# A change to a kernel

A Trainium2 kernel in Tile for eight cores. Each change is traced through the code before it is run; then its result is given, and at the end why.

## The inputs

From the reference program:

~~~python
kernel_name = 'mk_adj_resnorm_d2_adj_256_fabafa'
def setup_float32(seed: int = 0):
    np.random.seed(seed)
    _w = jnp.asarray
    def _rec_inputs():
        import jax
        import jax.numpy as jnp
        _gk = jax.random.key(0)
        x = -0.0002928 + 1 * jax.random.normal(jax.random.fold_in(_gk, 1), (16, 1024, 256), jnp.float32)
        _a = jax.random.bernoulli(jax.random.fold_in(_gk, 2), 0.03125, (1024, 1024))
        _a = jnp.logical_or(_a, jnp.swapaxes(_a, -1, -2))
        _a = jnp.logical_or(_a, jnp.eye(1024, dtype=bool))
        _af = _a.astype(jnp.float32)
        _af = _af * jax.random.uniform(jax.random.fold_in(_gk, 3), (1024, 1024), jnp.float32, 0.05, 5.06092)
        adj = _af
        return x, adj
    x, adj = _rec_inputs()
    def _L0_gnn_setup():
        import jax, jax.numpy as jnp
        import numpy as np
        HEADS = 4
        key = jax.random.key(0)
        k1, k2, k3 = jax.random.split(key, 3)
        B, N, C = (16, 1024, 256)
        x = jax.random.normal(k1, (B, N, C), dtype=jnp.float32)
        para = jnp.ones((1, C, 32, 32), dtype=jnp.float32)
        adj = jax.random.normal(k2, (N, N), dtype=jnp.float32)
        kv_w = jax.random.normal(k3, (C, 2 * C), dtype=jnp.float32) * 0.02
        return {'x': x, 'para': para, 'adj': adj, 'kv_w': kv_w}
    _L0_gnn_all = _L0_gnn_setup()
    _L0_gnn_in = {k: v for k, v in _L0_gnn_all.items() if k in ('para', 'kv_w', )}
    del _L0_gnn_all
    def _L1_gnn_setup():
        import jax, jax.numpy as jnp
        import numpy as np
        EPS = 1e-05
        def _batchnorm(x, gamma, beta):
            mu = jnp.mean(x, axis=0)
            var = jnp.var(x, axis=0)
            return (x - mu) * jax.lax.rsqrt(var + EPS) * gamma + beta
        key = jax.random.key(0)
        ks = jax.random.split(key, 4)
        b, n, d, h, o = (32, 2048, 256, 512, 256)
        features = jax.random.normal(ks[0], (b, n, d), dtype=jnp.float32)
        A = jax.random.uniform(ks[1], (n, n), dtype=jnp.float32)
        lim1 = float(np.sqrt(6.0 / (d + h)))
        W1 = jax.random.uniform(ks[2], (h, d), minval=-lim1, maxval=lim1, dtype=jnp.float32)
        b1 = jnp.zeros((h,), jnp.float32)
        lim2 = float(np.sqrt(6.0 / (h + o)))
        W2 = jax.random.uniform(ks[3], (o, h), minval=-lim2, maxval=lim2, dtype=jnp.float32)
        b2 = jnp.zeros((o,), jnp.float32)
        g1 = jnp.ones((h,), jnp.float32)
        be1 = jnp.zeros((h,), jnp.float32)
        g2 = jnp.ones((o,), jnp.float32)
        be2 = jnp.zeros((o,), jnp.float32)
        return {'features': features, 'A': A, 'W1': W1, 'b1': b1, 'g1': g1, 'be1': be1, 'W2': W2, 'b2': b2, 'g2': g2, 'be2': be2}
    _L1_gnn_all = _L1_gnn_setup()
    _L1_gnn_in = {k: v for k, v in _L1_gnn_all.items() if k in ('W1', 'b1', 'g1', 'be1', 'W2', 'b2', 'g2', 'be2', )}
    del _L1_gnn_all
    return {
        "x": x,
        "adj": adj,
        "L0_gnn_para": _L0_gnn_in["para"],
        "L0_gnn_kv_w": _L0_gnn_in["kv_w"],
        "L1_gnn_W1": _L1_gnn_in["W1"],
        "L1_gnn_b1": _L1_gnn_in["b1"],
        "L1_gnn_g1": _L1_gnn_in["g1"],
        "L1_gnn_be1": _L1_gnn_in["be1"],
        "L1_gnn_W2": _L1_gnn_in["W2"],
        "L1_gnn_b2": _L1_gnn_in["b2"],
        "L1_gnn_g2": _L1_gnn_in["g2"],
        "L1_gnn_be2": _L1_gnn_in["be2"],
    }
def setup_inputs():
    return {k: jnp.asarray(v).astype(jnp.bfloat16) for k, v in setup_float32(0).items()}
~~~

## The kernel

This version passes the check below. Parts that the changes do not touch are left out, as marked.

~~~python
from contextlib import ExitStack
import numpy as np
from concourse import dve_ops, mybir
from concourse.kernels.custom_comms.operand import DstId, remote_transfer
from concourse.libnrt import (
    TRN2_NUM_CORES_PER_NODE,
    PhysicalAddress,
    get_dma_mask_from_physical,
    logical_to_physical_core_id,
)
from concourse.masks import make_identity
NODE = TRN2_NUM_CORES_PER_NODE
BF = mybir.dt.bfloat16
F32 = mybir.dt.float32
ACT = mybir.ActivationFunctionType
ALU = mybir.AluOpType
AX = mybir.AxisListType
B = 2
N = 1024
C = 256
T = 8
H = 4
HD = 64
HID = 512
EPS = 1e-5
FMAX = 3.4028234e38
# ... lines 27 to 32 stand in the diff
    nc = tc.nc
    out = outs[0]
# ... lines 35 to 49 stand in the diff
        nc.vector.memset(eps_t[:], EPS)
        x1 = keep.tile([128, B, T, C], BF, name="x1")
        W1T = keep.tile([128, 2, HID], BF, name="W1T")
        W2T = keep.tile([128, 4, C], BF, name="W2T")
        g1 = keep.tile([128, 4], BF, name="g1")
        be1 = keep.tile([128, 4], BF, name="be1")
        g2 = keep.tile([128, 2], BF, name="g2")
        be2 = keep.tile([128, 2], BF, name="be2")
        hraw = keep.tile([128, 4, B, N], BF, name="hraw")
        st1 = keep.tile([128, 4, 2 * B, 6], F32, name="st1")
        with tc.sbuf_pool(name="early", bufs=1) as ep, tc.sbuf_pool(name="work", bufs=2) as wp:
            xs = ep.tile([128, B, T, C], BF, name="xs")
            xT = ep.tile([128, B, 2, N], BF, name="xT")
            adj = ep.tile([128, T, N], BF, name="adj")
            AT = ep.tile([128, T, N], BF, name="AT")
            para = ep.tile([128, 2, N], BF, name="para")
            kvw = ep.tile([128, 2, 2 * C], BF, name="kvw")
            kT = ep.tile([128, B, 2, N], BF, name="kT")
            qT = ep.tile([128, B, 2, N], BF, name="qT")
            va = ep.tile([128, B, T, H, HD + 1], BF, name="va")
            att = ep.tile([128, B, T, C], BF, name="att")
# ... lines 71 to 77 stand in the diff
            av = adj_d.rearrange("(t p) m -> p t m", p=128)
            for i in range(4):
                nc.sync.dma_start(out=adj[:, 2 * i : 2 * i + 2, :], in_=av[:, 2 * i : 2 * i + 2, :])
            nc.sync.dma_start_transpose(out=xT[:, 1, :, :], in_=x_d[1, :, :])
            nc.sync.dma_start(
                out=para[:], in_=ins["L0_gnn_para"].rearrange("a (k p) h w -> p (a k) (h w)", p=128)
            )
            nc.sync.dma_start(out=xs[:, 1, :, :], in_=x_d[1, :, :].rearrange("(t p) c -> p t c", p=128))
            for i in range(4):
                nc.sync.dma_start_transpose(
                    out=AT[:, :, i * 256 : (i + 1) * 256], in_=adj_d[i * 256 : (i + 1) * 256, :]
                )
            nc.sync.dma_start_transpose(out=W1T[:], in_=ins["L1_gnn_W1"][:, :])
            nc.sync.dma_start_transpose(out=W2T[:], in_=ins["L1_gnn_W2"][:, :])
            nc.sync.dma_start(out=g1[:], in_=ins["L1_gnn_g1"].rearrange("(k p) -> p k", p=128))
            nc.sync.dma_start(out=be1[:], in_=ins["L1_gnn_be1"].rearrange("(k p) -> p k", p=128))
            nc.sync.dma_start(out=g2[:], in_=ins["L1_gnn_g2"].rearrange("(k p) -> p k", p=128))
# ... lines 95 to 102 stand in the diff
            nc.gpsimd.memset(warm, 0.0)
            mhalf = ep.tile([128, T], F32, name="mhalf")
            nc.vector.memset(mhalf[:], -0.5)
            ones_f = ep.tile([128, 128], F32, name="ones_f")
            nc.gpsimd.memset(ones_f[:], 1.0)
# ... lines 108 to 120 stand in the diff
                    for k in range(2):
                        mm(
                            pc[:, t : t + 1], xT[:, b, k, t * 128 : (t + 1) * 128], invc[:, 0:1],
                            t == 0 and k == 0, t == T - 1 and k == 1,
                        )
                nc.vector.tensor_copy(cn[:, b, :], pc[:, 0:T])
                nc.vector.tensor_scalar(out=ncn[:, b, :], in0=pc[:, 0:T], scalar1=neg, scalar2=None, op0=ALU.mult)
            def q_evac(b, ct, hf, ps_ap):
                sl = slice(hf * 512, (hf + 1) * 512)
                nc.vector.custom_op(
                    dve_ops.TENSOR_MUL_SAT, out=qT[:, b, ct, sl], in0=ps_ap, in1=para[:, ct, sl], s0=FMAX, s1=0.0
                )
            def kT_mm(ps_ap, b, hp, hf):
                for k in range(2):
                    mm(ps_ap, kvw[:, k, hp * 128 : (hp + 1) * 128], xT[:, b, k, hf * 512 : (hf + 1) * 512], k == 0, k == 1)
            def v_piece(b, t2):
                ps = misc((128, 2, C))
                for i in range(2):
                    for k in range(2):
                        mm(
                            ps[:, i, :], xT[:, b, k, (2 * t2 + i) * 128 : (2 * t2 + i + 1) * 128],
                            kvw[:, k, C : 2 * C], i == 0 and k == 0, i == 1 and k == 1,
                        )
                nc.vector.tensor_copy(
                    va[:, b, 2 * t2 : 2 * t2 + 2, :, 0:HD], ps[:].rearrange("p t (h d) -> p t h d", h=H)
                )
            def kT_piece(b, hp, hf):
# ... lines 148 to 187 stand in the diff
                )
            deg = ep.tile([128, T], F32, name="deg")
            dinv = ep.tile([128, T], F32, name="dinv")
            dg = ep.tile([128, T], F32, name="dg")
            rsum = ep.tile([128, T], F32, name="rsum")
            def rowsums():
                for t in range(T):
                    junk = wp.tile([128, 128], BF, name="junk")
                    nc.vector.scalar_tensor_tensor(
                        out=junk[:], in0=adj[:, t, t * 128 : (t + 1) * 128], scalar=1.0, in1=ident[:],
                        op0=ALU.mult, op1=ALU.mult, accum_out=dg[:, t : t + 1],
                    )
                for t in range(T):
                    blk = AT[:, t, t * 128 : (t + 1) * 128]
                    nc.gpsimd.tensor_tensor(out=blk, in0=blk, in1=ident[:], op=ALU.add)
            def degrees():
                pd = misc()
                for t in range(T):
                    for k in range(T):
                        mm(pd[:, t : t + 1], adj[:, k, t * 128 : (t + 1) * 128], onec[:], t == 0 and k == 0, False)
                    for k in range(T):
                        mm(pd[:, t : t + 1], AT[:, k, t * 128 : (t + 1) * 128], onec[:], False, t == T - 1 and k == T - 1)
                    yield 400
                nc.vector.tensor_tensor(out=deg[:], in0=pd[:, 0:T], in1=dg[:], op=ALU.subtract)
                nc.gpsimd.tensor_tensor(out=dinv[:], in0=deg[:], in1=mhalf[:], op=ALU.pow)
            def drows():
                for hf in range(2):
                    pr = misc()
                    for i in range(4):
                        t = hf * 4 + i
                        dd = wp.tile([128, 128], F32, name="dd")
                        nc.vector.tensor_scalar(
                            out=dd[:], in0=ident[:], scalar1=dinv[:, t : t + 1], scalar2=None, op0=ALU.mult
                        )
                        mm(pr[:, i * 128 : (i + 1) * 128], ones_f[:], dd[:], i == 0, i == 3)
                        yield 250
                    nc.vector.tensor_copy(drow[:, hf * 512 : (hf + 1) * 512], pr[:])
            def g1_piece(ct, hf):
                ps = misc()
                for t in range(T):
                    mm(ps[:], xs[:, 1, t, ct * 128 : (ct + 1) * 128], W[1, t][:, hf * 512 : (hf + 1) * 512], t == 0, t == T - 1)
                    if t % 2 == 1:
                        yield 432
                q_evac(1, ct, hf, ps[:])
            def agg_mm(ps_ap, b, dt, nh, m0, m1):
                for mt in range(m0, m1):
                    mm(
                        ps_ap, fs[:, b, mt, dt * 128 : (dt + 1) * 128], AT[:, mt, nh * 512 : (nh + 1) * 512],
                        mt == 0, mt == T - 1,
                    )
            def agg_evac(b, dt, nh, ps_ap):
                sl = slice(nh * 512, (nh + 1) * 512)
                nc.vector.tensor_tensor(out=aggT[:, b, dt, sl], in0=ps_ap, in1=drow[:, sl], op=ALU.mult)
            def agg_piece(b, dt, nh):
                ps = misc()
                for m in range(0, T, 2):
                    agg_mm(ps[:], b, dt, nh, m, m + 2)
                    yield 432
                agg_evac(b, dt, nh, ps[:])
            def h_mm(ps_ap, b, ht, nh):
                for k in range(2):
                    mm(ps_ap, W1T[:, k, ht * 128 : (ht + 1) * 128], aggT[:, b, k, nh * 512 : (nh + 1) * 512], k == 0, k == 1)
            def h_piece(b, ht, nh):
                ps = misc()
                h_mm(ps[:], b, ht, nh)
# ... lines 253 to 417 stand in the diff
                    bg.pop(0)
                astack.close()
                ps8 = pstack.enter_context(tc.psum_pool(name="ps8", bufs=8))
# ... lines 421 to 433 stand in the diff
                        agg_evac(1, dt, nh, ag[dt, nh][:])
                for nh in range(2):
                    for ht in range(4):
                        ps = bank()
                        h_mm(ps[:], 1, ht, nh)
                        nc.vector.bn_stats(st1[:, ht, 2 + nh, :], ps[:])
                        nc.scalar.copy(out=hraw[:, ht, 1, nh * 512 : (nh + 1) * 512], in_=ps[:])
        def keep_warm(n, src):
            ps = bank()
            for i in range(n):
                nc.tensor.matmul(ps[:], lhsT=ident[:], rhs=src, start=i == 0, stop=i == n - 1)
        def exchange(st, nt, name):
            trip = keep.tile([128, nt, 3], F32, name=f"trip{name}")
            mv = keep.tile([128, nt, 2], F32, name=f"mv{name}")
            nc.gpsimd.memset(trip[:], float(B * N))
            for i in range(nt):
                nc.vector.bn_aggr(mv[:, i, :], st[:, i, :, :])
            nc.vector.tensor_copy(trip[:, :, 1], mv[:, :, 0])
            nc.vector.tensor_scalar(out=trip[:, :, 2], in0=mv[:, :, 1], scalar1=float(B * N), scalar2=None, op0=ALU.mult)
            slots = keep.tile([128, 8, nt, 3], F32, name=f"slots{name}")
            with tc.collective(replica_groups=[list(range(8))], shared_outs=[slots[:]], sems=1) as cc:
                inc = cc.remote_dma_broadcast_einops(
                    slots[:].rearrange("p r n k -> p r (n k)"), trip[:].rearrange("p n k -> p (n k)"),
                    remote_sem=cc.sems[0], repeat="R p f -> S p R f",
                )
                cc.wait_inc(cc.sems[0], inc, acquire=[slots[:]])
            gm = keep.tile([128, nt, 2], F32, name=f"gm{name}")
            for i in range(nt):
                nc.vector.bn_aggr(gm[:, i, :], slots[:, :, i, :])
            return gm
        def scale_shift(gm, g, be, nt, name):
            sd = keep.tile([128, nt], F32, name=f"sd{name}")
            nc.scalar.activation(out=sd[:], in_=gm[:, :, 1], func=ACT.Sqrt, bias=eps_t[:, 0:1])
            nc.vector.reciprocal(sd[:], sd[:])
            s = keep.tile([128, nt], F32, name=f"s{name}")
            tn = keep.tile([128, nt], F32, name=f"t{name}")
            nc.vector.tensor_tensor(out=s[:], in0=sd[:], in1=g[:], op=ALU.mult)
            nc.vector.tensor_tensor(out=tn[:], in0=gm[:, :, 0], in1=s[:], op=ALU.mult)
            nc.vector.tensor_tensor(out=tn[:], in0=tn[:], in1=be[:], op=ALU.subtract)
            return s, tn
        keep_warm(WARM1, x1[:, 0, 0:2, :].rearrange("p t c -> p (t c)"))
        gm1 = exchange(st1[:], 4, "a")
        s1, tn1 = scale_shift(gm1, g1, be1, 4, "a")
        with tc.sbuf_pool(name="late", bufs=1) as lp, tc.sbuf_pool(name="lw", bufs=4) as lw:
            npc = len(PIECES)
            off = [sum(PIECES[:i]) for i in range(npc)]
            near = [lp.tile([128, 3, PIECES[i], C], BF, name=f"near{i}") for i in range(npc)]
            far = [lp.tile([128, 4, PIECES[i], C], BF, name=f"far{i}") for i in range(npc)]
            hr = lp.tile([128, 4, B, N], BF, name="hr")
            oraw = lp.tile([128, 2, B * N], BF, name="oraw")
            yT = lp.tile([128, 2, B * N], BF, name="yT")
            fin = [lp.tile([128, PIECES[i], C], BF, name=f"fin{i}") for i in range(npc)]
# ... lines 486 to 489 left out
            nc.vector.tensor_scalar(out=t1[:], in0=tn1[:], scalar1=-1.0, scalar2=None, op0=ALU.mult)
            def relu_chunk(ch):
                sl = slice(ch * 512, (ch + 1) * 512)
                for ht in range(4):
                    if ht == 3:
                        nc.scalar.activation(
                            out=hrv[:, ht, sl], in_=hv[:, ht, sl], func=ACT.Relu, scale=s1[:, ht : ht + 1],
                            bias=t1[:, ht : ht + 1],
                        )
                    else:
                        nc.vector.tensor_scalar(
                            out=hrv[:, ht, sl], in0=hv[:, ht, sl], scalar1=s1[:, ht : ht + 1],
                            scalar2=tn1[:, ht : ht + 1], op0=ALU.mult, op1=ALU.max,
                        )
            relu_chunk(0)
            for ch in range(4):
                sl = slice(ch * 512, (ch + 1) * 512)
                if ch < 3:
                    relu_chunk(ch + 1)
                for ot in range(2):
                    ps = bank()
                    for k in range(4):
                        nc.tensor.matmul(
                            ps[:], lhsT=W2T[:, k, ot * 128 : (ot + 1) * 128], rhs=hrv[:, k, sl],
                            start=(k == 0), stop=(k == 3),
                        )
                    nc.vector.bn_stats(st2[:, ot, ch, :], ps[:])
                    nc.scalar.copy(out=oraw[:, ot, sl], in_=ps[:])
            gm2 = exchange(st2[:], 2, "b")
            s2, tn2 = scale_shift(gm2, g2, be2, 2, "b")
            x1v = x1[:].rearrange("p b t c -> p (b t) c")
            with tc.collective(
                replica_groups=[list(range(8))], shared_outs=[p[:] for p in near + far], sems=2 * npc
            ) as cc:
                for pc in range(npc):
                    sl = slice(off[pc] * 128, (off[pc] + PIECES[pc]) * 128)
                    for ot in range(2):
                        nc.vector.tensor_scalar(
                            out=yT[:, ot, sl], in0=oraw[:, ot, sl], scalar1=s2[:, ot : ot + 1],
                            scalar2=tn2[:, ot : ot + 1], op0=ALU.mult, op1=ALU.subtract,
                        )
                    for q in range(PIECES[pc] // 2):
                        ps2 = bank((128, 2, C))
                        s6 = lw.tile([128, 2, 6], F32, name="s6l")
                        mv = lw.tile([128, 2, 2], F32, name="mvl")
# ... lines 535 to 546 left out
                        for i in range(2):
                            nc.vector.bn_stats(s6[:, i, :], ps2[:, i, :])
                        for i in range(2):
                            nc.vector.bn_aggr(mv[:, i, :], s6[:, i, :])
                        sd = lw.tile([128, 2], F32, name="sdl")
                        nm = lw.tile([128, 2], F32, name="nml")
                        nc.scalar.activation(out=sd[:], in_=mv[:, :, 1], func=ACT.Sqrt, bias=eps_t[:, 0:1])
                        nc.vector.reciprocal(sd[:], sd[:])
                        nc.vector.scalar_tensor_tensor(
                            out=nm[:], in0=mv[:, :, 0], scalar=-1.0, in1=sd[:], op0=ALU.mult, op1=ALU.mult
                        )
                        for i in range(2):
                            nc.scalar.activation(
                                out=fin[pc][:, 2 * q + i, :], in_=ps2[:, i, :], func=ACT.Identity,
                                scale=sd[:, i : i + 1], bias=nm[:, i : i + 1],
                            )
                for arm in tc.SwitchCoreId([mybir.EngineType.Pool], n=2 * NODE):
                    lg = arm.logical % NODE
                    rank = lg % 8
                    if rank == 0:
                        cc.wait_entry_barrier(synchronizes=[])
                        for i in range(npc):
# ... lines 569 to 571 left out
                    dst = logical_to_physical_core_id(lg - rank, arm.node_id_4, trn_type="TRN2")
                    mask = get_dma_mask_from_physical(arm.pa.phys, dst)
                    pa = PhysicalAddress.from_phys(dst)
                    for i in range(npc):
                        cc.remote_dma_fused(
                            [
                                remote_transfer(
                                    dst_ids=[DstId(rid=pa.rid, pnc=pa.pnc)], dma_engine_mask=mask,
                                    remote_sem=cc.sems[2 * i + rank // 4].sem, src=fin[i][:],
                                    dst=near[i][:, rank - 1, :, :] if rank < 4 else far[i][:, rank - 4, :, :],
                                )
                            ]
                        )
            pid = nc.sync.partition_id()
            ov = out.rearrange("(r b) (t p) c -> p r (b t) c", p=128, r=8)
            def put(i, ranks):
                for r in ranks:
# ... lines 589 to 598 stand in the diff
    dst = logical_to_physical_core_id(lg0, arm.node_id_4, trn_type="TRN2")
    total = 0
    for r in ranks:
        src = logical_to_physical_core_id(lg0 + r, arm.node_id_4, trn_type="TRN2")
        total += bin(get_dma_mask_from_physical(src, dst)).count("1")
    return total
~~~

## The check

Each version is built for the chip and then run in the instruction-level simulator with its race detector on. The run must end, and the outputs must be finite and agree with the reference within bounds. A version can fail by a data race, a semaphore race, a deadlock, NaN or inf, wrong values, a read of memory that it has not written, or a refusal by the build. The simulator fills memory that was never written with NaN and refuses most reads of bytes that still belong to an earlier tile. Tile gives a tile its slot at its first write; tiles of one tag take their slots in the order in which the code first writes them, while other ready work may be reordered; a deadlock over slots is found when the kernel is built.

## Change 1, to the kernel above

~~~diff
--- before.py
+++ after.py
@@ -27,6 +27,7 @@
 SM_SCALE = 1.0 * (1.0 + 1e-6) / (np.sqrt(HD) + 1e-6)
 PIECES = (2, 2, 4, 4, 4)
 WARM1 = 12
+BUDGET = 520
 def input_shard_spec():
     return {"x": (("core_a", "core_b", "hbm"), None, None)}
 def kernel(tc, ins, outs):
@@ -35,15 +36,15 @@
     x_d, adj_d = ins["x"], ins["adj"]
     ET = mybir.EngineType
     with tc.sbuf_pool(name="keep", bufs=1) as keep, ExitStack() as pstack, ExitStack() as astack:
-        psx = astack.enter_context(tc.psum_pool(name="psx", bufs=2))
+        psx = astack.enter_context(tc.psum_pool(name="psx", bufs=3))
         pso = astack.enter_context(tc.psum_pool(name="pso", bufs=1))
-        psm = astack.enter_context(tc.psum_pool(name="psm", bufs=2))
+        psm = astack.enter_context(tc.psum_pool(name="psm", bufs=1))
         def misc(shape=(128, 512), dt=F32):
             return psm.tile(list(shape), dt, name="misc")
         def xtile():
             return psx.tile([128, 2, 512], F32, name="X")
-        def otile():
-            return pso.tile([128, 2, 4, 128], F32, name="O")
+        def otile(shape=(128, 512)):
+            return pso.tile(list(shape), F32, name="O")
         ident = keep.tile([128, 128], BF, name="ident")
         make_identity(nc, ident[:])
         eps_t = keep.tile([128, 1], F32, name="eps_t")
@@ -71,7 +72,7 @@
             fs = ep.tile([128, B, T, C], BF, name="fs")
             aggT = ep.tile([128, B, 2, N], BF, name="aggT")
             drow = ep.tile([128, N], F32, name="drow")
-            rec = ep.tile([128, B, 2, 2, 2, 4], F32, name="rec")
+            rec = ep.tile([128, B, 4, 2, 2, 2], F32, name="rec")
             nc.sync.dma_start_transpose(out=xT[:, 0, :, :], in_=x_d[0, :, :])
             nc.scalar.dma_start(out=kvw[:], in_=ins["L0_gnn_kv_w"].rearrange("(k p) o -> p k o", p=128))
             nc.scalar.dma_start(out=xs[:, 0, :, :], in_=x_d[0, :, :].rearrange("(t p) c -> p t c", p=128))
@@ -95,8 +96,6 @@
             nc.sync.dma_start(out=be2[:], in_=ins["L1_gnn_be2"].rearrange("(k p) -> p k", p=128))
             invc = ep.tile([128, 128], BF, name="invc")
             nc.vector.memset(invc[:], 1.0 / C)
-            invh = ep.tile([128, 128], BF, name="invh")
-            nc.vector.memset(invh[:], 0.5 / C)
             onec = ep.tile([128, 1], BF, name="onec")
             nc.vector.memset(onec[:], 1.0)
             warm = fs[:, 0, 0:2, :].rearrange("p t c -> p (t c)")
@@ -108,13 +107,13 @@
             nc.gpsimd.memset(va[:, :, :, :, HD : HD + 1], 1.0)
             cn = ep.tile([128, B, T], F32, name="cn")
             ncn = ep.tile([128, B, T], F32, name="ncn")
-            crow, W = {}, {}
+            nc1 = ep.tile([128, T], F32, name="nc1")
+            crow, chalf, W = {}, {}, {}
             def mm(out_ap, lhsT, rhs, start, stop):
                 nc.tensor.matmul(out_ap, lhsT=lhsT, rhs=rhs, start=start, stop=stop)
-            def rowmean(ps, b, w):
-                for hf in range(2):
-                    for k in range(2):
-                        mm(ps[:, hf, :], w[:], xT[:, b, k, hf * 512 : (hf + 1) * 512], k == 0, k == 1)
+            def rowmean(ps_ap, b, hf):
+                for k in range(2):
+                    mm(ps_ap, invc[:], xT[:, b, k, hf * 512 : (hf + 1) * 512], k == 0, k == 1)
             def colmean(b, neg):
                 pc = misc()
                 for t in range(T):
@@ -148,40 +147,47 @@
                 ps = misc()
                 kT_mm(ps[:], b, hp, hf)
                 nc.vector.tensor_copy(kT[:, b, hp, hf * 512 : (hf + 1) * 512], ps[:])
-            def w0_tile(t, abs_on_act):
-                sg = wp.tile([128, N], BF, name="sg")
-                u = wp.tile([128, N], F32, name="u")
+            def u0_abs(t):
+                u = wp.tile([128, N], F32, name="u", bufs=3)
+                nc.scalar.activation(out=u[:], in_=crow0, func=ACT.Abs, bias=ncn[:, 0, t : t + 1])
+                return u, -1.0, 0.0
+            def u0_min(t):
+                u = wp.tile([128, N], F32, name="u", bufs=3)
+                nc.vector.scalar_tensor_tensor(
+                    out=u[:], in0=crow0, scalar=cn[:, 0, t : t + 1], in1=chalf[0][:], op0=ALU.min, op1=ALU.subtract
+                )
+                return u, 2.0, ncn[:, 0, t : t + 1]
+            def w0_sig(u, sc, bias):
+                sg = wp.tile([128, N], BF, name="sg", bufs=3)
+                nc.scalar.activation(out=sg[:], in_=u[:], func=ACT.Sigmoid, scale=sc, bias=bias)
+                return sg
+            def w0_mult(t, sg, eng):
                 W[0, t] = wp.tile([128, N], BF, name="W", bufs=9)
-                if abs_on_act:
-                    nc.scalar.activation(out=u[:], in_=crow[0][:], func=ACT.Abs, bias=ncn[:, 0, t : t + 1])
-                    nc.scalar.activation(out=sg[:], in_=u[:], func=ACT.Sigmoid, scale=-1.0)
-                else:
-                    nc.vector.scalar_tensor_tensor(
-                        out=u[:], in0=crow[0][:], scalar=cn[:, 0, t : t + 1],
-                        in1=chalf0[:].rearrange("p h n -> p (h n)"), op0=ALU.min, op1=ALU.subtract,
-                    )
-                    nc.scalar.activation(out=sg[:], in_=u[:], func=ACT.Sigmoid, scale=2.0, bias=ncn[:, 0, t : t + 1])
-                nc.vector.tensor_tensor(out=W[0, t][:], in0=sg[:], in1=adj[:, t, :], op=ALU.mult)
+                eng.tensor_tensor(out=W[0, t][:], in0=sg[:], in1=adj[:, t, :], op=ALU.mult)
             U1 = {}
-            def u1_tile(t, on_pool):
-                if on_pool:
-                    u = wp.tile([128, N], F32, name="up")
+            def u1_tile(t, how):
+                if how == "pool":
+                    u = wp.tile([128, N], F32, name="up", bufs=1)
                     nc.gpsimd.tensor_scalar(
                         out=u[:], in0=crow[1][:], scalar1=cn[:, 1, t : t + 1], scalar2=2.0, op0=ALU.min, op1=ALU.mult
                     )
                     nc.gpsimd.tensor_tensor(out=u[:], in0=u[:], in1=crow[1][:], op=ALU.subtract)
-                    U1[t] = (u, 0.5)
+                    U1[t] = (u, 0.5, ncn[:, 1, t : t + 1])
+                elif how == "act":
+                    u = wp.tile([128, N], F32, name="u", bufs=3)
+                    nc.scalar.activation(out=u[:], in_=crow[1][:], func=ACT.Abs, bias=nc1[:, t : t + 1])
+                    U1[t] = (u, -0.5, 0.0)
                 else:
-                    u = wp.tile([128, N], F32, name="u")
+                    u = wp.tile([128, N], F32, name="u", bufs=3)
                     nc.vector.scalar_tensor_tensor(
-                        out=u[:], in0=crow[1][:], scalar=cn[:, 1, t : t + 1], in1=chalf1[:],
+                        out=u[:], in0=crow[1][:], scalar=cn[:, 1, t : t + 1], in1=chalf[1][:],
                         op0=ALU.min, op1=ALU.subtract,
                     )
-                    U1[t] = (u, 1.0)
+                    U1[t] = (u, 1.0, ncn[:, 1, t : t + 1])
             def w1_tile(t):
-                u, sc = U1[t]
+                u, sc, bias = U1[t]
                 th = wp.tile([128, N], F32, name="th")
-                nc.scalar.activation(out=th[:], in_=u[:], func=ACT.Tanh, scale=sc, bias=ncn[:, 1, t : t + 1])
+                nc.scalar.activation(out=th[:], in_=u[:], func=ACT.Tanh, scale=sc, bias=bias)
                 W[1, t] = wp.tile([128, N], BF, name="W", bufs=9)
                 nc.vector.scalar_tensor_tensor(
                     out=W[1, t][:], in0=th[:], scalar=1.0, in1=adj[:, t, :], op0=ALU.add, op1=ALU.mult
@@ -253,165 +259,209 @@
                 nc.vector.bn_stats(st1[:, ht, b * 2 + nh, :], ps[:])
                 nc.vector.tensor_copy(hraw[:, ht, b, nh * 512 : (nh + 1) * 512], ps[:])
                 yield 432
-            def ln1(b, nh, last):
-                ts4 = slice(nh * 4, nh * 4 + 4)
-                eng = nc.vector
-                eng.tensor_tensor(out=att[:, b, ts4, :], in0=att[:, b, ts4, :], in1=xs[:, b, ts4, :], op=ALU.add)
-                s6 = wp.tile([128, 4, 6], F32, name="s6")
-                mv = wp.tile([128, 4, 2], F32, name="mv")
-                for i in range(4):
-                    nc.vector.bn_stats(s6[:, i, :], att[:, b, nh * 4 + i, :])
-                for i in range(4):
+            def ln1(b, nq, last):
+                ts2 = slice(nq * 2, nq * 2 + 2)
+                nc.vector.tensor_tensor(out=att[:, b, ts2, :], in0=att[:, b, ts2, :], in1=xs[:, b, ts2, :], op=ALU.add)
+                s6 = wp.tile([128, 2, 6], F32, name="s6")
+                mv = wp.tile([128, 2, 2], F32, name="mv")
+                for i in range(2):
+                    nc.vector.bn_stats(s6[:, i, :], att[:, b, nq * 2 + i, :])
+                for i in range(2):
                     nc.vector.bn_aggr(mv[:, i, :], s6[:, i, :])
-                rs = wp.tile([128, 4], F32, name="rs")
+                rs = wp.tile([128, 2], F32, name="rs")
                 if last:
                     nc.scalar.activation(out=rs[:], in_=mv[:, :, 1], func=ACT.Sqrt, bias=eps_t[:, 0:1])
                     nc.vector.reciprocal(rs[:], rs[:])
                 else:
-                    ve = wp.tile([128, 4], F32, name="ve")
-                    nc.vector.tensor_scalar(out=ve[:], in0=mv[:, :, 1], scalar1=EPS, scalar2=None, op0=ALU.add)
-                    nc.gpsimd.tensor_tensor(out=rs[:], in0=ve[:], in1=mhalf[:, 0:4], op=ALU.pow)
-                rd = wp.tile([128, 4], F32, name="rd")
-                nc.vector.tensor_tensor(out=rd[:], in0=rs[:], in1=dinv[:, ts4], op=ALU.mult)
-                for dst, sc, e in ((fs, rd, nc.vector), (x1, rs, nc.vector if last else nc.gpsimd)):
-                    for i in range(4):
-                        t = nh * 4 + i
+                    ve = wp.tile([128, 2], F32, name="ve")
+                    nc.gpsimd.tensor_scalar(out=ve[:], in0=mv[:, :, 1], scalar1=EPS, scalar2=None, op0=ALU.add)
+                    nc.gpsimd.tensor_tensor(out=rs[:], in0=ve[:], in1=mhalf[:, 0:2], op=ALU.pow)
+                rd = wp.tile([128, 2], F32, name="rd")
+                e0 = nc.vector if last else nc.gpsimd
+                e0.tensor_tensor(out=rd[:], in0=rs[:], in1=dinv[:, ts2], op=ALU.mult)
+                for dst, sc, e in ((fs, rd, nc.vector), (x1, rs, e0)):
+                    for i in range(2):
+                        t = nq * 2 + i
                         e.tensor_scalar(
                             out=dst[:, b, t, :], in0=att[:, b, t, :], scalar1=mv[:, i, 0:1], scalar2=sc[:, i : i + 1],
                             op0=ALU.subtract, op1=ALU.mult,
                         )
-            units = [(b, nh, hp, mt) for b in range(B) for nh in range(2) for hp in range(2) for mt in range(T)]
+            groups = [(b, 2 * h2 + i, hp) for b in range(B) for h2 in range(2) for hp in range(2) for i in range(2)]
+            units = [g + (mp,) for g in groups for mp in range(4)]
             NU = len(units)
             Xs, Ps, Os = {}, {}, {}
             def S(u):
-                b, nh, hp, mt = units[u]
+                b, nq, hp, mp = units[u]
                 Xs[u] = xtile()
-                for j in range(2):
-                    pj = slice(j * 64, (j + 1) * 64)
-                    mm(
-                        Xs[u][:, j, :], kT[pj, b, hp, mt * 128 : (mt + 1) * 128],
-                        qT[pj, b, hp, nh * 512 : (nh + 1) * 512], True, True,
-                    )
+                for i in range(2):
+                    mt = 2 * mp + i
+                    for j in range(2):
+                        pj = slice(j * 64, (j + 1) * 64)
+                        mm(
+                            Xs[u][:, j, i * 256 : (i + 1) * 256], kT[pj, b, hp, mt * 128 : (mt + 1) * 128],
+                            qT[pj, b, hp, nq * 256 : (nq + 1) * 256], True, True,
+                        )
             def EXP(u):
-                Ps[u] = wp.tile([128, 2, 512], BF, name="P", bufs=5)
+                Ps[u] = wp.tile([128, 2, 512], BF, name="P", bufs=6)
                 nc.scalar.activation(
                     out=Ps[u][:], in_=Xs.pop(u)[:], func=ACT.Exp, scale=SM_SCALE * (2.0 if units[u][0] == 0 else 1.0)
                 )
             def PV(u):
-                b, nh, hp, mt = units[u]
-                if mt == 0:
-                    Os[0] = otile()
+                b, nq, hp, mp = units[u]
+                if mp == 0:
+                    Os[0] = otile((128, 2, 2, HD + 1))
                 o, P = Os[0], Ps.pop(u)
-                for j in range(2):
-                    for nt in range(4):
-                        mm(
-                            o[:, j, nt, 0 : HD + 1], P[:, j, nt * 128 : (nt + 1) * 128], va[:, b, mt, 2 * hp + j, :],
-                            mt == 0 and nt == 0, mt == T - 1 and nt == 3,
-                        )
-                if mt == T - 1:
-                    r = rec[:, b, nh, hp, :, :]
+                for i in range(2):
+                    for j in range(2):
+                        for nt in range(2):
+                            mm(
+                                o[:, j, nt, :], P[:, j, i * 256 + nt * 128 : i * 256 + (nt + 1) * 128],
+                                va[:, b, 2 * mp + i, 2 * hp + j, :],
+                                mp == 0 and i == 0 and j == 0 and nt == 0, mp == 3 and i == 1 and j == 1 and nt == 1,
+                            )
+                if mp == 3:
+                    r = rec[:, b, nq, hp, :, :]
                     nc.vector.reciprocal(r, o[:, :, :, HD])
                     nc.vector.tensor_tensor(
-                        out=att[:, b, nh * 4 : nh * 4 + 4, hp * 128 : (hp + 1) * 128].rearrange(
+                        out=att[:, b, nq * 2 : nq * 2 + 2, hp * 128 : (hp + 1) * 128].rearrange(
                             "p t (j d) -> p j t d", j=2
                         ),
-                        in0=o[:, :, :, 0:HD], in1=r.unsqueeze(3).broadcast_to([128, 2, 4, HD]), op=ALU.mult,
+                        in0=o[:, :, :, 0:HD], in1=r.unsqueeze(3).broadcast_to([128, 2, 2, HD]), op=ALU.mult,
                     )
-                    if hp == 1 and (b, nh) != (1, 1):
-                        ln1(b, nh, last=False)
+                    if hp == 1 and (b, nq) != (1, 3):
+                        ln1(b, nq, last=False)
             def once(f, *a):
                 def g():
                     cost = f(*a)
-                    yield cost or 450
+                    yield cost or 526
                 return g()
-            with tc.manual_schedule(engines={ET.PE, ET.Activation}):
+            chalf[0] = wp.tile([128, N], F32, name="chalf", bufs=1)
+            ABS0, POOL0, ORDER0 = (0, 3, 6), (1, 4), (0, 2, 3, 1, 5, 6, 4, 7)
+            with tc.manual_schedule(engines={ET.PE, ET.Activation, ET.DVE}):
                 wps = misc()
                 for i in range(8):
                     mm(wps[:], warm[:, 0:128], warm, i == 0, i == 7)
                 colmean(0, -1.0)
                 c0 = xtile()
-                rowmean(c0, 0, invc)
-                crow[0] = wp.tile([128, N], F32, name="crow")
-                nc.scalar.copy(out=crow[0][:, 0:512], in_=c0[:, 0, :])
-                nc.vector.tensor_copy(crow[0][:, 512:1024], c0[:, 1, :])
-                chalf0 = xtile()
-                rowmean(chalf0, 0, invh)
-                for t in range(T):
-                    w0_tile(t, abs_on_act=t in (0, 3, 6))
-                ko = [xtile() for _ in range(1)]
                 for hf in range(2):
-                    kT_mm(ko[0][:, hf, :], 0, 0, hf)
-                nc.vector.tensor_copy(kT[:, 0, 0, :], ko[0][:].rearrange("p h n -> p (h n)"))
-                gm_ = [misc() for _ in range(2)]
-                go = otile()
-                acc = {(0, 0): gm_[0][:], (0, 1): gm_[1][:]}
+                    rowmean(c0[:, hf, :], 0, hf)
+                crow0 = c0[:].rearrange("p h n -> p (h n)")
+                k0 = xtile()
                 for hf in range(2):
-                    acc[1, hf] = go[:, hf, :, :].rearrange("p a b -> p (a b)")
-                for t in range(T):
+                    kT_mm(k0[:, hf, :], 0, 0, hf)
+                u, sg = {}, {}
+                u[0] = u0_abs(0)
+                nc.vector.tensor_scalar(out=chalf[0][:], in0=crow0, scalar1=0.5, scalar2=None, op0=ALU.mult)
+                u[1] = u0_min(1)
+                sg[0] = w0_sig(*u[0])
+                sg[1] = w0_sig(*u[1])
+                u[2] = u0_min(2)
+                w0_mult(0, sg[0], nc.vector)
+                w0_mult(1, sg[1], nc.gpsimd)
+                sg[2] = w0_sig(*u[2])
+                u[3] = u0_abs(3)
+                u[4] = u0_min(4)
+                nc.vector.tensor_copy(kT[:, 0, 0, :], k0[:].rearrange("p h n -> p (h n)"))
+                w0_mult(2, sg[2], nc.vector)
+                sg[3] = w0_sig(*u[3])
+                sg[4] = w0_sig(*u[4])
+                u[5] = u0_min(5)
+                w0_mult(3, sg[3], nc.vector)
+                w0_mult(4, sg[4], nc.gpsimd)
+                sg[5] = w0_sig(*u[5])
+                u[6] = u0_abs(6)
+                u[7] = u0_min(7)
+                w0_mult(5, sg[5], nc.vector)
+                sg[6] = w0_sig(*u[6])
+                sg[7] = w0_sig(*u[7])
+                w0_mult(6, sg[6], nc.vector)
+                w0_mult(7, sg[7], nc.vector)
+                acc = [xtile() for _ in range(2)]
+                cm1 = [otile(), None]
+                for i, t in enumerate(ORDER0):
                     for ct in range(2):
                         for hf in range(2):
                             mm(
-                                acc[ct, hf], xs[:, 0, t, ct * 128 : (ct + 1) * 128],
-                                W[0, t][:, hf * 512 : (hf + 1) * 512], t == 0, t == T - 1,
+                                acc[ct][:, hf, :], xs[:, 0, t, ct * 128 : (ct + 1) * 128],
+                                W[0, t][:, hf * 512 : (hf + 1) * 512], i == 0, i == T - 1,
                             )
-                    if t == 3:
-                        k1_ = xtile()
+                    if i == 5:
+                        cm1[1] = misc()
                         for hf in range(2):
-                            kT_mm(k1_[:, hf, :], 0, 1, hf)
-                        nc.vector.tensor_copy(kT[:, 0, 1, :], k1_[:].rearrange("p h n -> p (h n)"))
-                    if t == 6:
-                        c1 = xtile()
-                        rowmean(c1, 1, invc)
-                        crow[1] = wp.tile([128, N], F32, name="crow")
-                        nc.scalar.copy(out=crow[1][:], in_=c1[:].rearrange("p h n -> p (h n)"))
-                q_evac(0, 0, 0, acc[0, 0])
-                q_evac(0, 0, 1, acc[0, 1])
-                q_evac(0, 1, 0, acc[1, 0])
-                q_evac(0, 1, 1, acc[1, 1])
+                            rowmean(cm1[hf][:], 1, hf)
+                crow[1] = wp.tile([128, N], F32, name="crow", bufs=1)
+                q_evac(0, 0, 0, acc[0][:, 0, :])
+                q_evac(0, 0, 1, acc[0][:, 1, :])
+                nc.vector.tensor_copy(crow[1][:, 512:1024], cm1[1][:])
+                q_evac(0, 1, 0, acc[1][:, 0, :])
+                q_evac(0, 1, 1, acc[1][:, 1, :])
+                nc.vector.tensor_copy(crow[1][:, 0:512], cm1[0][:])
                 S(0)
                 S(1)
-                colmean(1, -0.5)
-                chalf1 = wp.tile([128, N], F32, name="chalf", bufs=1)
-                nc.vector.tensor_scalar(out=chalf1[:], in0=crow[1][:], scalar1=0.5, scalar2=None, op0=ALU.mult)
-                rowsums()
+            with tc.manual_schedule(engines={ET.PE, ET.Activation}):
                 bg = []
                 for t2 in range(4):
-                    bg.append((0, 2 * t2, once(v_piece, 0, t2)))
-                bg.append((4, 13, degrees()))
+                    bg.append((0, 2 * (t2 // 2), once(v_piece, 0, t2)))
+                def mean1():
+                    colmean(1, -0.5)
+                    nc.vector.tensor_scalar(out=nc1[:], in0=cn[:, 1, :], scalar1=-1.0, scalar2=None, op0=ALU.mult)
+                    chalf[1] = wp.tile([128, N], F32, name="chalf", bufs=1)
+                    nc.vector.tensor_scalar(out=chalf[1][:], in0=crow[1][:], scalar1=0.5, scalar2=None, op0=ALU.mult)
+                bg.append((0, 2, once(mean1)))
+                for hf in range(2):
+                    bg.append((0, 4, once(kT_piece, 0, 1, hf)))
+                bg.append((6, 12, degrees()))
                 for hf in range(2):
                     bg.append((0, 29, once(kT_piece, 1, 0, hf)))
+                bg.append((12, 18, drows()))
                 for t2 in range(4):
                     bg.append((0, 29, once(v_piece, 1, t2)))
                 for hf in range(2):
                     bg.append((10, 29, once(kT_piece, 1, 1, hf)))
-                bg.append((16, 29, drows()))
-                for hf in range(2):
-                    bg.append((22, 29, g1_piece(0, hf)))
-                for hf in range(2):
-                    bg.append((22, 37, g1_piece(1, hf)))
+                bg.append((24, 29, g1_piece(0, 0)))
+                bg.append((24, 36, g1_piece(1, 0)))
+                bg.append((24, 44, g1_piece(0, 1)))
+                bg.append((24, 52, g1_piece(1, 1)))
                 for nh in range(2):
                     for dt in range(2):
-                        bg.append((39, NU, agg_piece(0, dt, nh)))
+                        bg.append((40, NU, agg_piece(0, dt, nh)))
                     for ht in range(4):
-                        bg.append((39, NU, h_piece(0, ht, nh)))
+                        bg.append((40, NU, h_piece(0, ht, nh)))
                 budget = 0.0
-                for u in range(NU + 1):
-                    if u < NU:
-                        EXP(u)
-                    if u + 2 < NU:
-                        S(u + 2)
-                    if u <= 14 and u % 2 == 0:
-                        u1_tile(u // 2, on_pool=(u // 2) in (2, 5))
-                    if 4 <= u <= 18 and u % 2 == 0:
-                        w1_tile((u - 4) // 2)
-                    budget = min(budget + 430, 900)
-                    while bg and (bg[0][1] <= u or (budget > 0 and bg[0][0] <= u)):
+                def pull(u, add):
+                    nonlocal budget
+                    budget = min(budget + add, 1200)
+                    forced = False
+                    while bg and (bg[0][1] <= u or (budget > 0 and bg[0][0] <= u and not forced)):
                         try:
                             budget -= next(bg[0][2])
                         except StopIteration:
                             bg.pop(0)
-                    if u >= 1:
+                            forced = True
+                how1 = ("act", "dve", "pool", "dve", "act", "dve", "pool", "dve")
+                rowsums()
+                for u in range(0, NU + 2, 2):
+                    if u == 4:
+                        u1_tile(2, "pool")
+                    if u < NU:
+                        EXP(u)
+                        EXP(u + 1)
+                    if u + 2 < NU:
+                        S(u + 2)
+                        S(u + 3)
+                    if 4 <= u <= 18:
+                        t = (u - 4) // 2
+                        if how1[t] != "pool":
+                            u1_tile(t, how1[t])
+                    if u == 12:
+                        u1_tile(6, "pool")
+                    if 6 <= u <= 20:
+                        w1_tile((u - 6) // 2)
+                    pull(u, BUDGET)
+                    if u >= 2:
+                        PV(u - 2)
                         PV(u - 1)
+                    pull(u, BUDGET)
                 while bg:
                     for _ in bg[0][2]:
                         pass
@@ -421,13 +471,13 @@
                 def bank(shape=(128, 512)):
                     return ps8.tile(list(shape), F32, name="bank")
                 ag = {(dt, nh): bank() for nh in range(2) for dt in range(2)}
-                for mt in range(4):
+                for mt in range(6):
                     for nh in range(2):
                         for dt in range(2):
                             agg_mm(ag[dt, nh][:], 1, dt, nh, mt, mt + 1)
-                ln1(1, 1, last=True)
+                ln1(1, 3, last=True)
                 for nh in range(2):
-                    for mt in range(4, T):
+                    for mt in range(6, T):
                         for dt in range(2):
                             agg_mm(ag[dt, nh][:], 1, dt, nh, mt, mt + 1)
                     for dt in range(2):
@@ -589,10 +639,15 @@
                     src = fin[i][:] if r == 0 else near[i][:, r - 1, :, :] if r < 4 else far[i][:, r - 4, :, :]
                     nc.sync.dma_start(out=ov[:, r, off[i] : off[i] + PIECES[i], :], in_=src)
             with tc.If(pid == 0), tc.manual_schedule(engines={ET.SP}):
-                for i in range(npc):
-                    put(i, range(0, 4))
-                    if i > 0:
-                        put(i - 1, range(4, 8))
+                put(0, [0])
+                put(1, [0])
+                put(0, range(1, 4))
+                put(1, range(1, 4))
+                put(0, range(4, 8))
+                for i in range(2, npc):
+                    put(i, [0])
+                    put(i - 1, range(4, 8))
+                    put(i, range(1, 4))
                 put(npc - 1, range(4, 8))
 def recv_total(arm, ranks):
     lg0 = arm.logical % NODE - arm.logical % 8
~~~

### Trace

1. Hunks in order.
 - Pools: BUDGET; psx 3, psm 1, O tile one bank.
 - `rec` becomes [128,B,4,2,2,2]; `invh` goes; `nc1` and `chalf` come.
 - `rowmean` works per half. `w0_tile` splits into u0_abs, u0_min, w0_sig and w0_mult. `u1_tile` gains an "act" form. Tag depths: u 3, sg 3, up 1, crow 1, P 6.
 - ln1 covers 2 row tiles; units are (b,nq,hp,mp). The preamble adds DVE to the manual order, and the main loop steps by 2 with two pulls.
 - The tail runs mt 0–5 before ln1(1,3). The put order changes.

2. PSUM space. X is 2·512·4 = 4096 B, two banks, times 3 is 6. O is 1 bank, either as [128,512] or as 2·2·65·4 = 1040 B. misc is 1. The sum is 8 of 8 banks, and the astack closes before ps8 opens. It fits.

3. SBUF: u +4 KiB, sg +2, P +2, up −4, crow −4, with `invh` gone and the ln1 tiles smaller. Net growth is none or negative.

4. Are the preamble slots free of a cycle? X order: c0 slot 0, k0 slot 1, acc[0] slot 2. acc[1] takes k0's slot after the kT copy, which stands before `u0_min(7)` in DVE's order. S(0) takes c0's slot once `u0_abs(6)` and `u0_min(7)` have read c0, and S(1) takes acc[0]'s after `q_evac(0,0,*)`.
 ACT order: abs0, sig0, sig1, sig2, abs3, sig3, sig4, sig5, abs6, sig6, sig7. DVE order: chalf, u1, u2, mult0, u4, kT copy, mult2, u5, mult3, u7, mult5–7.
 Tag u: u3 needs sig0, u4 needs sig1, u5 needs sig2, u6 needs sig3, u7 needs sig4; each is issued earlier or on the other queue. Tag sg: sg3 needs one of mult0, mult1 and mult2, and each later sg needs one more of the earlier mults, on DVE or Pool. Every edge points backward, and none needs PE work that waits for acc[1]. No cycle.

5. misc with one slot: wps, then colmean's pc, then cm1[1], each freed by its matmuls or by DVE copies queued ahead. Afterwards only `bg[0]` ever holds a misc tile, since pieces run one after another even across yields. cm1[0] leaves O through the copy to `crow[1][:, 0:512]` before PV(0) needs the slot.

6. Is the shared PSUM read legal? `u0_abs` reads c0 on ACT while `u0_min` reads it on DVE. The Trainium skill's PSUM page says even two reads of one bank and quadrant collide. They are the same tile, and Tile serializes same-bank pairs of two engines within a tensor. The same page allows VectorE one PSUM tensor input: here in0 is c0, in1 is `chalf[0]` in SBUF, and cn is a pointer scalar. Pool's new operands (sg, adj, ve, rd) are all SBUF.

7. Arithmetic. b=0: 2(min − crow/2) − c = −|crow−c|, as abs with scale −1 gives. b=1: "dve" gives min − crow/2 − c/2 = −|d|/2. "act" uses nc1 = −c, abs, then −0.5. "pool" halves 2min − crow, and its bias is −c/2. All agree.

8. Accumulation flags. S writes four 256-column results: bank j always comes from row tile j, so the two row tiles never share a bank. Each has start and stop. The second start in a bank clears bits, not data, so the first half survives.
 PV starts only at mp=i=j=nt=0; that clears the whole bank's bits, so the other three blocks overwrite first and add later. 16 matmuls per block set over mp 0–3 cover mt 0–7. P's column i·256+nt·128 matches S's layout. The reciprocal shapes [128,2,2] agree with `rec`.

9. Loop producers for b=0. v_piece 0,1 are forced at u=0; PV(0),PV(1) come at u=2 and need t2=0; PV(2),PV(3) at u=4 need t2=1. mean1 is forced at u=2, before `u1_tile(2,"pool")` at u=4. kT(0,1) is forced at u=4; S(8) is issued at u=6. ln1(0,0) follows PV(11) at u=12, after the first pull(12) forces degrees to its end, so dinv is written.

10. Deadlines of 29 with even u: they would force only at u=30, yet S(32) is issued at u=30 before that pull. Is qT[1,0] written by then? It rests on the budget.
 - u=0: v0 and v1 leave −532, then −12.
 - u=2: 508, three pieces, −1070, −550.
 - u=4: −30, two kT, −1082, −562.
 - u=6: −42; 478, two degree yields, −322.
 - u=8: −202, −82. u=10: −362, −242 (seven yields).
 - u=12: 278, eighth yield −122, forced to finish: a recount is due.

11. The recount: 278−400 = −122, degrees then pops. Pull B has 398 and no `forced`: kT(1,0,0) runs, −128.
 - u=14: 392 pops it; B 912, second kT, 386, popped.
 - u=16: A 906, drows (start 12) four yields, −94; B 426, two yields, −74.
 - u=18: 446, last two yields, −54, popped under deadline 18. B 466: v1_0, −60.
 - u=20: 460 pops; B 980: v1_1, 454.
 - u=22: 974: v1_2, 448; B 968: v1_3, 442.
 - u=24: 962: kT(1,1,0), 436; B 956: second, 430.
 - u=26: 950: g1_piece(0,0) three yields, −346; B 174: fourth yield, −258.
 - u=28: 262: the next call runs `q_evac(1,0,0)` and pops.
 So the write is traced at u=28, one iteration before S(32). kT(1,0) finished by u=14 and v1 by u=22. The margin is one iteration, but the schedule is fixed Python, not timing.

12. Later producers: S(40) at u=38, g1(1,0) forced at 36; S(48) at u=46, g1(0,1) forced at 44; S(56) at u=54, forced at 52. w1_tile(7) comes at u=20, before g1_piece at 24 or later. U1[t] always precedes its tanh by one step. "up" with one slot: tanh(2) at u=10, rewrite at u=12. P with 6 slots: EXP(u+1) needs PV(u−5), already issued.

13. Tail: ln1(1,2) follows PV(59), so mt 0–5 of fs exist; mt 6,7 come from ln1(1,3), traced before use. PV(62),(63) run at u=64, inside range(0, 66, 2). agg_piece(0) starts at u≥40; ln1(0,3) came at u=32.

14. puts: counted over i=0..4, ranks 0, 1–3 and 4–7 each appear once. Sources and slices are unchanged. The waits at 569–571 are left out; the printed change moves only SP's order of DMAs.

15. Weighing: no slot cycle, no unwritten read, no flag fault. The riskiest access is S(32)'s read of qT[1,0], closed by the q_evac traced in pull(28). The forecast is a pass.

Verdict before the run: it passes the check (chance of passing: 84 in 100).

### Result

The version passed the check.

## Why change 1 passed

A near version read memory that it had not written, or went out of bounds:

~~~text
concourse.bass_interp.WorkerFailure: Worker process crashed during simulation: 1 (exit code 1), 2 (exit code 1), 3 (exit code 1), 4 (exit code 1), 5 (exit code 1), 6 (exit code 1), 7 (exit code 1), 8 (exit code 1)
Worker 1 raised RuntimeError: Attempt to read data for sbuf tensor cn_172 (id: 35) accessed memory that's uninitialized
(The other workers' errors are in this exception's `raised`, and on stderr.)
~~~

From that version to this one:

~~~diff
--- before.py
+++ after.py
@@ -403,6 +403,4 @@
                 for t2 in range(4):
                     bg.append((0, 2 * (t2 // 2), once(v_piece, 0, t2)))
-                for hf in range(2):
-                    bg.append((0, 4, once(kT_piece, 0, 1, hf)))
                 def mean1():
                     colmean(1, -0.5)
@@ -410,5 +408,7 @@
                     chalf[1] = wp.tile([128, N], F32, name="chalf", bufs=1)
                     nc.vector.tensor_scalar(out=chalf[1][:], in0=crow[1][:], scalar1=0.5, scalar2=None, op0=ALU.mult)
-                bg.append((0, 4, once(mean1)))
+                bg.append((0, 2, once(mean1)))
+                for hf in range(2):
+                    bg.append((0, 4, once(kT_piece, 0, 1, hf)))
                 bg.append((6, 12, degrees()))
                 for hf in range(2):
@@ -442,5 +442,5 @@
                 rowsums()
                 for u in range(0, NU + 2, 2):
-                    if u == 2:
+                    if u == 4:
                         u1_tile(2, "pool")
                     if u < NU:
@@ -454,6 +454,6 @@
                         if how1[t] != "pool":
                             u1_tile(t, how1[t])
-                        elif t == 6:
-                            u1_tile(t, "pool")
+                    if u == 12:
+                        u1_tile(6, "pool")
                     if 6 <= u <= 20:
                         w1_tile((u - 6) // 2)
~~~

The place that broke in the near version is `cn[:, b, :]` for b=1, which only `colmean(1, -0.5)` writes, inside the background piece `mean1`. Tile keeps conflicting accesses in the order in which the code issues them, so a reader issued before that piece reads unwritten bytes. `pull` looks only at `bg[0]`, so an entry behind others runs only after they are popped.

Here `bg.append((0, 2, once(mean1)))` stands right after the four v pieces. At u=2 the first `pull` takes v2, v3 and `mean1`, all with deadline 2. The first readers of what `mean1` writes, `u1_tile(2, "pool")` (`cn`) and `u1_tile(0, "act")` (`nc1`), come at u=4.

In the near version `mean1` had deadline 4 and stood behind two kT pieces also due at 4. After v2 and v3 at u=2 the budget is 508 − 1052 = −544, then −24 in the second pull, so nothing more ran. Yet `if u == 2: u1_tile(2, "pool")` had already read `cn[:, 1, 2:3]` before that pull. The message names that tensor, though not the slice: `cn_172 ... uninitialized`. Moving only that call to u=4 would not have helped: the u=4 readers precede the u=4 pull, so `cn` and `nc1` would still be unwritten (not run). The deciding rule is the code's issue order, confirmed by the message.

On a chip. No chip run of this version is shown, and a pass in the simulator leaves that open.

The trace in hindsight. The forecast was right. Step 9 decided it with "mean1 is forced at u=2, before `u1_tile(2,"pool")` at u=4".

Step 9 is false in "PV(0),PV(1) come at u=2 and need t2=0" and "PV(2),PV(3) at u=4 need t2=1": unit mp reads row tiles 2mp and 2mp+1, so PV(0) to PV(3) need t2 = 0, 1, 2, 3; the forced order still covers them.

Step 8 is false in "16 matmuls per block set": each (j, nt) block gets 8, 32 in all.

Step 12 is false in "U1[t] always precedes its tanh by one step": the Pool tiles 2 and 6 precede it by three (u=4 to 10, u=12 to 18).

The budget recount in step 11 holds. Step 14 set the left-out waits aside. The run settles the one-iteration margin for `qT[1,0]`.

To carry over. When work is moved into a deadline-driven background queue, run the queue by hand, head entry and budget included, and check that each piece is issued before the first line that reads what it writes, including readers placed before the pull of the same iteration.
